# GpSimd result-scatter loop of the expert phase: a small scratch tile and a Pool memset beside the indirect DMAs

A Trainium2 kernel in raw Bass, reviewed for correctness before it was run.

## The reference

~~~python
import numpy as np
import jax
import jax.numpy as jnp
def _softmax(x, axis=-1):
    return jax.nn.softmax(x, axis=axis)
def _gelu(x):
    return jax.nn.gelu(x, approximate=True)
def _silu(x):
    return jax.nn.silu(x)
def _sigmoid(x):
    return jax.nn.sigmoid(x)
def _layernorm(x, axis=-1, eps=1e-05):
    m = jnp.mean(x, axis=axis, keepdims=True)
    v = jnp.var(x, axis=axis, keepdims=True)
    return (x - m) / jnp.sqrt(v + eps)
def _scatter_add(tgt, idx, src, axis=0):
    return tgt.at[idx].add(src)
def _segment_sum(src, seg, n):
    return jax.ops.segment_sum(src, seg, n)
kernel_name = 'mk_macaron_d1_jaxref_r8_d97eaf'
def setup_inputs(seed: int=0):
    np.random.seed(seed)
    _w = jnp.asarray
    def _L0_attn_setup():
        import jax, jax.numpy as jnp
        import numpy as np
        HIDDEN = 128
        TILE = 128
        key = jax.random.key(seed)
        ks = jax.random.split(key, 9)
        B, S, D = (2, 512, HIDDEN)
        s = 1.0 / np.sqrt(D)
        return {'batch': jax.random.normal(ks[0], (B, S, D), jnp.float32), 'Wq': jax.random.normal(ks[1], (D, D), jnp.float32) * s, 'bq': jax.random.normal(ks[2], (D,), jnp.float32) * 0.01, 'Wk': jax.random.normal(ks[3], (D, D), jnp.float32) * s, 'bk': jax.random.normal(ks[4], (D,), jnp.float32) * 0.01, 'Wv': jax.random.normal(ks[5], (D, D), jnp.float32) * s, 'bv': jax.random.normal(ks[6], (D,), jnp.float32) * 0.01, 'Wo': jax.random.normal(ks[7], (D, D), jnp.float32) * s, 'bo': jax.random.normal(ks[8], (D,), jnp.float32) * 0.01}
    _L0_attn_in = _L0_attn_setup()
    def _L0_ffn_setup():
        import jax, jax.numpy as jnp
        import numpy as np
        TOP_K = 2
        E = 8
        D = 128
        F = 256
        B, S = (2, 128)
        key = jax.random.key(seed)
        ks = jax.random.split(key, 8)
        sc = 0.02
        return {'x_bsD': jax.random.normal(ks[0], (B, S, D), dtype=jnp.float32), 'router_DE': jax.random.normal(ks[1], (D, E), dtype=jnp.float32) * sc, 'w_in_shared_FD': jax.random.normal(ks[2], (F, D), dtype=jnp.float32) * sc, 'w_out_shared_DF': jax.random.normal(ks[3], (D, F), dtype=jnp.float32) * sc, 'w_swiglu_FD': jax.random.normal(ks[4], (F, D), dtype=jnp.float32) * sc, 'w_in_eDF': jax.random.normal(ks[5], (E, D, F), dtype=jnp.float32) * sc, 'w_swiglu_eDF': jax.random.normal(ks[6], (E, D, F), dtype=jnp.float32) * sc, 'w_out_eFD': jax.random.normal(ks[7], (E, F, D), dtype=jnp.float32) * sc}
    _L0_ffn_in = _L0_ffn_setup()
    _d = {'L0_attn_batch': _L0_attn_in['batch'], 'L0_attn_Wq': _L0_attn_in['Wq'], 'L0_attn_bq': _L0_attn_in['bq'], 'L0_attn_Wk': _L0_attn_in['Wk'], 'L0_attn_bk': _L0_attn_in['bk'], 'L0_attn_Wv': _L0_attn_in['Wv'], 'L0_attn_bv': _L0_attn_in['bv'], 'L0_attn_Wo': _L0_attn_in['Wo'], 'L0_attn_bo': _L0_attn_in['bo'], 'L0_ffn_router_DE': _L0_ffn_in['router_DE'], 'L0_ffn_w_in_shared_FD': _L0_ffn_in['w_in_shared_FD'], 'L0_ffn_w_out_shared_DF': _L0_ffn_in['w_out_shared_DF'], 'L0_ffn_w_swiglu_FD': _L0_ffn_in['w_swiglu_FD'], 'L0_ffn_w_in_eDF': _L0_ffn_in['w_in_eDF'], 'L0_ffn_w_swiglu_eDF': _L0_ffn_in['w_swiglu_eDF'], 'L0_ffn_w_out_eFD': _L0_ffn_in['w_out_eFD']}
    _x0 = _d['L0_attn_batch']
    _d['L0_attn_batch'] = jax.random.normal(jax.random.fold_in(jax.random.key(seed), 1), (16, 512, 128), dtype=_x0.dtype)
    del _x0
    return _d
def reference(L0_attn_batch, L0_attn_Wq, L0_attn_bq, L0_attn_Wk, L0_attn_bk, L0_attn_Wv, L0_attn_bv, L0_attn_Wo, L0_attn_bo, L0_ffn_router_DE, L0_ffn_w_in_shared_FD, L0_ffn_w_out_shared_DF, L0_ffn_w_swiglu_FD, L0_ffn_w_in_eDF, L0_ffn_w_swiglu_eDF, L0_ffn_w_out_eFD):
    def _L0_attn_ref(batch, Wq, bq, Wk, bk, Wv, bv, Wo, bo):
        import jax, jax.numpy as jnp
        import numpy as np
        HIDDEN = 128
        TILE = 128
        B, S, D = batch.shape
        scale = 1.0 / np.sqrt(D)
        T = S // TILE
        q = batch @ Wq.T + bq
        k = batch @ Wk.T + bk
        v = batch @ Wv.T + bv
        k_t = k.reshape(B, T, TILE, D)
        v_t = v.reshape(B, T, TILE, D)
        scores = jnp.einsum('bqd,btkd->btqk', q, k_t) * scale
        w = jax.nn.softmax(scores, axis=-1)
        out = jnp.einsum('btqk,btkd->bqd', w, v_t)
        norm = w.sum(axis=-1).sum(axis=1)[..., None]
        out = out / (norm + 1e-06)
        return out @ Wo.T + bo
    def _L0_ffn_ref(x_bsD, router_DE, w_in_shared_FD, w_out_shared_DF, w_swiglu_FD, w_in_eDF, w_swiglu_eDF, w_out_eFD):
        import jax, jax.numpy as jnp
        import numpy as np
        TOP_K = 2
        E = 8
        D = 128
        F = 256
        B, S = (2, 128)
        b, s, d = x_bsD.shape
        x_aD = x_bsD.reshape(-1, d)
        a = x_aD.shape[0]
        scores_aE = x_aD @ router_DE
        topv_aK, topi_aK = jax.lax.top_k(scores_aE, TOP_K)
        masked_aE = jnp.full_like(scores_aE, -jnp.inf)
        masked_aE = masked_aE.at[jnp.arange(a)[:, None], topi_aK].set(topv_aK)
        gates_Ea = jax.nn.sigmoid(masked_aE.astype(jnp.float32)).astype(x_aD.dtype).T
        routed_in_EaD = x_aD[None, :, :] * gates_Ea[:, :, None]
        routed_in_EaD = jax.lax.stop_gradient(routed_in_EaD)
        mid_EaF = jnp.einsum('ead,edf->eaf', routed_in_EaD, w_in_eDF)
        sw_EaF = jnp.einsum('ead,edf->eaf', routed_in_EaD, w_swiglu_eDF)
        h_EaF = jax.nn.silu(mid_EaF) * sw_EaF
        out_EaD = jnp.einsum('eaf,efd->ead', h_EaF, w_out_eFD)
        shared_aF = jax.nn.silu(x_aD @ w_in_shared_FD.T) * (x_aD @ w_swiglu_FD.T)
        shared_out_aD = jax.lax.stop_gradient(shared_aF @ w_out_shared_DF.T)
        out_aD = shared_out_aD + jnp.sum(out_EaD, axis=0)
        return out_aD.reshape(b, s, d)
    x = L0_attn_batch
    x = x + 0.5 * _L0_ffn_ref(_layernorm(x, axis=-1), L0_ffn_router_DE, L0_ffn_w_in_shared_FD, L0_ffn_w_out_shared_DF, L0_ffn_w_swiglu_FD, L0_ffn_w_in_eDF, L0_ffn_w_swiglu_eDF, L0_ffn_w_out_eFD)
    x = x + _L0_attn_ref(_layernorm(x, axis=-1), L0_attn_Wq, L0_attn_bq, L0_attn_Wk, L0_attn_bk, L0_attn_Wv, L0_attn_bv, L0_attn_Wo, L0_attn_bo)
    x = x + 0.5 * _L0_ffn_ref(_layernorm(x, axis=-1), L0_ffn_router_DE, L0_ffn_w_in_shared_FD, L0_ffn_w_out_shared_DF, L0_ffn_w_swiglu_FD, L0_ffn_w_in_eDF, L0_ffn_w_swiglu_eDF, L0_ffn_w_out_eFD)
    return x
_drawn_inputs = setup_inputs
def setup_inputs(seed=0):
    import zlib
    import numpy as np
    out = dict(_drawn_inputs(seed))
    spreads = {}
    factors = {'L0_attn_bq': 8.0,
     'L0_attn_bk': 8.0,
     'L0_attn_bv': 5.242,
     'L0_attn_bo': 5.433,
     'L0_ffn_router_DE': 8.0,
     'L0_ffn_w_in_shared_FD': 6.836,
     'L0_ffn_w_out_shared_DF': 6.76,
     'L0_ffn_w_swiglu_FD': 6.826,
     'L0_ffn_w_in_eDF': 8.0,
     'L0_ffn_w_swiglu_eDF': 8.0,
     'L0_ffn_w_out_eFD': 8.0}
    for name, (base, spread) in spreads.items():
        noise = np.random.default_rng([zlib.crc32(name.encode()), seed]).standard_normal(out[name].shape)
        drawn = base * np.exp(spread * noise) if base else spread * noise
        out[name] = jnp.asarray(drawn.astype(out[name].dtype))
    for name, factor in factors.items():
        out[name] = (out[name] * factor).astype(out[name].dtype)
    return out
~~~

## The kernel before

This version passed the check below.

Parts that the change does not touch are left out, as marked.

~~~python
from contextlib import ExitStack
import concourse.bass as bass
from concourse import mybir
F32 = mybir.dt.float32
F32R = mybir.dt.float32r
BF16 = mybir.dt.bfloat16
I32 = mybir.dt.int32
U32 = mybir.dt.uint32
ACT = mybir.ActivationFunctionType
ALU = mybir.AluOpType
AXX = mybir.AxisListType.X
P = 128
BT = 4
TOPK = 2
EPS = 1e-5
ds = bass.ds
class Steps:
    def __init__(self, eng, sem, n=0):
        self.eng, self.sem, self.n = eng, sem, n
    def did(self, ins):
        ins.then_inc(self.sem, 1)
        self.n += 1
        return ins
    def mark(self):
        return self.sem, self.n
    def settle(self):
        self.eng.wait_ge(self.sem, self.n)
def macaron(nc, batch, wq, bq, wk, bk, wv, bv, wo, bo, router, w_in_sh, w_out_sh, w_sw_sh,
            w_in_e, w_sw_e, w_out_e, out):
    B, S, D = batch.shape
    E, _, F = w_in_e.shape
    N = B * S
    T = N // P
    NB = T // BT
    W = BT * P
    G = S // P
    FC = F // P
    assert D == P and S == W and FC == 2 and E == 8
    CAP = N + 2 * P
    SLOTS = 8
    XB = 10
    NT = TOPK * T // 2 + E - 1
    NW = -(-NT // SLOTS)
    NTAB = NW * SLOTS
    DUMMY = 8
    assert NTAB - TOPK * T // 2 <= DUMMY
    AT_DEST, AT_GATE = D, D + 1
    ROW = D + 2
    PADS = TOPK * N
    SCALE = float(D) ** -0.5
    SENT = BT * TOPK * 16
    RB = 4
    AB = 3
    YBUFS = 4
    EARLY = 3
    GROUPS = [(0, 1), (1, 4), (4, 8), (8, 12), (12, 16)]
    LAST_OF = {hi - 1: g for g, (lo, hi) in enumerate(GROUPS)}
    FIRST_OF = {lo: g for g, (lo, hi) in enumerate(GROUPS)}
    x_t = batch.rearrange("b (j p) d -> p (b j) d", p=P)
    out_t = out.rearrange("b (j p) d -> p (b j) d", p=P)
    pairs = nc.dram_tensor("pairs", [E * CAP + DUMMY * 2 * P, ROW], F32).ap()
    results = nc.dram_tensor("results", [PADS + (E + DUMMY) * 2 * P, D], F32).ap()
    results_t = results[0:PADS, :].rearrange("(k t p) d -> p k t d", k=TOPK, p=P)
    with ExitStack() as ctx:
        def sb(name, shape, dt=F32, mem=ctx):
            return mem.enter_context(nc.sbuf_tensor(name, shape, dt))
        def sem(name):
            return ctx.enter_context(nc.semaphore(name))
        def sems(name, n):
            return [sem(f"{name}{i}") for i in range(n)]
        bank = [ctx.enter_context(nc.psum_tensor(f"bank{i}", [P, 512], F32)) for i in range(8)]
        X = sb("X", [P, T, D])
        XTR = sb("XTR", [P, N])
        WE = sb("WE", [P, E * 4 * F], F32R)
        WOE = sb("WOE", [P, E * FC * D])
        SHH = sb("SHH", [P, 2 * F], F32R)
        SHL = sb("SHL", [P, 2 * F], F32R)
        WOS = sb("WOS", [P, FC, D])
        WT = sb("WT", [P, 3, D])
        RT = sb("RT", [P, E])
        bq_s = sb("bq_s", [P, 1])
        bk_s = sb("bk_s", [P, 1])
        bias2 = sb("bias2", [2, 2, D], F32R)
        one2 = sb("one2", [2, P], F32R)
        ident = sb("ident", [P, P])
        before = sb("before", [P, P], BF16)
        ones = sb("ones", [P, P], BF16)
        expert_no = sb("expert_no", [P, E])
        region = sb("region", [P, E])
        next_row = sb("next_row", [P, E])
        dest = sb("dest", [P, TOPK, T], I32)
        pad_rows = sb("pad_rows", [P, 2 * E, ROW])
        pad_at = sb("pad_at", [1, E], I32)
        eps_c = sb("eps_c", [P, 1])
        ints = sb("ints", [P, E * 2], I32)
        tile_no = sb("tile_no", [1, NTAB])
        places = sb("places", [1, SLOTS])
        upto = sb("upto", [1, E, E])
        tile_i = sb("tile_i", [1, NTAB], I32)
        expert_of = sb("expert_of", [1, NTAB])
        row_of = sb("row_of", [1, NTAB], I32)
        words_f = sb("words_f", [1, NW])
        words_of = sb("words_of", [1, NW], I32)
        tcnt = sb("tcnt", [1, 4, E])
        tcnt_i = sb("tcnt_i", [1, 2, E], I32)
        tee = sb("tee", [1, E, E])
        tot_t = sb("tot_t", [1, 3, NTAB])
        tbl_s = sb("tbl", [1, NTAB, E])
        SC = sb("SC", [P, BT, E])
        TOP = sb("TOP", [P, 2, BT, 8])
        TOPI = sb("TOPI", [P, BT, 8], U32)
        TNH = sb("TNH", [P, 2, BT, TOPK])
        HOT = sb("HOT", [P, BT, TOPK, E])
        HOTB = sb("HOTB", [P, BT, E], BF16)
        RANK = sb("RANK", [P, BT, E])
        PICK = sb("PICK", [P, BT, TOPK, E])
        POS = sb("POS", [P, RB, BT, TOPK], U32)
        vec = sem("vector_steps")
        act_s = sem("scalar_steps")
        pool_s = sem("pool_steps")
        k = dict((n, sem(n)) for n in (
            "router_loaded weights_loaded small_loaded bias_loaded prep_turned prep_split prep_folded prep_done consts "
            "table_done pads_known pads_written padded "
            "std1 stats1 normed xt_turned xt_copied xt_split scored topped gate_raw gated picked ranked "
            "rank_taken pay1 pay2 placed up0 up1 silu0 silu1 hid0 hid1 down shared_added xt_high weights_high "
            "xs_scaled xs_turned xs_high xs_low e_weights e_up0 e_up1 e_silu e_hid e_down e_out "
            "summed a_added a_stats a_log a_rstd a_shift a_normed a_turned a_copied q_made k_made v_made "
            "q_ready k_ready v_ready weighed updated r_stats r_log r_rstd kept_split combined").split())
        x_loaded = sems("x_loaded", len(GROUPS))
        y_loaded = sems("y_loaded", 2)
        yf_loaded = sems("yf_loaded", YBUFS)
        scattered1 = sems("scattered1_", RB)
        scattered2 = sems("scattered2_", AB)
        xs_loaded = sems("xs_loaded", XB)
        y_sent = sems("y_sent", XB)
        stored = sems("stored", 2)
        s_made = sems("s_made", BT)
        m_ready = sems("m_ready", BT)
        probs_ready = sems("probs_ready", BT)
        scaled = sems("scaled", 2)
        p_turned = sems("p_turned", BT)
        p_copied = sems("p_copied", BT)
        av_made = sems("av_made", BT)
        def x_block(b):
            return X[:, BT * b:BT * b + BT, :]
        def x_tile(b, j):
            return X[:, BT * b + j:BT * b + j + 1, :]
        def chunk(ap, j):
            return ap[:, j * P:(j + 1) * P]
        block = ctx.enter_context(nc.Block())
        vec_at = [0]
        def pe_rank(pe, n, to):
            pe.wait_ge(k["picked"], n + 1)
            if n:
                pe.wait_ge(k["rank_taken"], n)
            rk = to[:, 64:64 + BT * E]
            hot = HOTB[:, :, :].rearrange("p j e -> p (j e)")
            pe.matmul(rk, before[:, :], hot, start=True, stop=False)
            for s in range(1, BT):
                pe.matmul(rk[:, s * E:], ones[:, :], hot[:, 0:(BT - s) * E], start=False, stop=(s == BT - 1))
            tot = to[:, 64 + BT * E:64 + (BT + 1) * E]
            for j in range(BT):
                mm = pe.matmul(tot, ones[:, :], hot[:, j * E:(j + 1) * E], start=(j == 0), stop=(j == BT - 1))
            mm.then_inc(k["ranked"], 1)
        def pe_turn(pe, n, pay, to):
            pe.wait_ge(k["normed"], n + 1)
            for j in range(BT):
                mm = pe.transpose(chunk(to, j), pay[:, 0, j, 0:D], ident[:, :])
            mm.then_inc(k["xt_turned"], 1)
        def pe_score(pe, n, xt):
            pe.wait_ge(k["xt_copied"], n + 1)
            if n:
                pe.wait_ge(k["topped"], n)
            for j in range(BT):
                mm = pe.matmul(bank[1][:, j * E:(j + 1) * E], chunk(xt, j), RT[:, :], start=True, stop=True)
            mm.then_inc(k["scored"], 1)
        def dve_top(dve, st, n):
            dve.wait_ge(k["scored"], n + 1)
            st.did(dve.tensor_copy(SC[:, :, :].rearrange("p j e -> p (j e)"), bank[1][:, 0:BT * E]))
            st.settle()
            for j in range(BT):
                ins = dve.max(TOP[:, n % 2, j, :], SC[:, j, :])
            ins.then_inc(k["topped"], 1)
        def dve_pick(dve, st, n):
            dve.wait_ge(k["topped"], n + 1)
            for j in range(BT):
                ins = dve.max_index(TOPI[:, j, :], TOP[:, n % 2, j, :], SC[:, j, :])
            st.did(ins)
            st.settle()
            st.did(dve.tensor_tensor(HOT[:, :, :, :],
                                     TOPI[:, :, 0:TOPK].unsqueeze(3).to_broadcast([P, BT, TOPK, E]),
                                     expert_no[:, :].unsqueeze(1).unsqueeze(1).to_broadcast([P, BT, TOPK, E]),
                                     ALU.is_equal))
            st.settle()
            dve.tensor_tensor(HOTB[:, :, :], HOT[:, :, 0, :], HOT[:, :, 1, :], ALU.add).then_inc(k["picked"], 1)
        def dve_place(dve, st, n, buf, ranks):
            dve.wait_ge(k["ranked"], n + 1)
            st.did(dve.tensor_tensor(RANK[:, :, :], ranks[:, 64:64 + BT * E].rearrange("p (j e) -> p j e", e=E),
                                     next_row[:, :].unsqueeze(1).to_broadcast([P, BT, E]), ALU.add))
            st.settle()
            dve.tensor_tensor(next_row[:, :], ranks[:, 64 + BT * E:64 + (BT + 1) * E], next_row[:, :], ALU.add)\
                .then_inc(k["rank_taken"], 1)
            st.did(dve.tensor_tensor(PICK[:, :, :, :], HOT[:, :, :, :],
                                     RANK[:, :, :].unsqueeze(2).to_broadcast([P, BT, TOPK, E]), ALU.mult))
            st.settle()
            with nc.allow_low_precision(reason="row numbers: whole, below 2^24"):
                dve.tensor_reduce(POS[:, buf, :, :], PICK[:, :, :, :], AXX, ALU.add).then_inc(k["placed"], 1)
        def pool_scatter(pool, n, buf, pay, sent):
            pool.wait_ge(k["pay1"], n + 1)
            pool.wait_ge(k["gated"], n + 1)
            pool.wait_ge(k["placed"], n + 1)
            for j in range(BT):
                for c in range(TOPK):
                    pool.indirect_dma_start(pairs, bass.IndirectOffsetOnAxis(ap=POS[:, buf, j, c:c + 1], axis=0),
                                            pay[:, c, j, :], None).then_inc(sent, 16)
        def dve_table_ends(dve, st, ffn):
            dve.wait_ge(k["rank_taken"], NB * (ffn + 1))
            dve.tensor_copy(pad_at[:, :], next_row[0:1, :]).then_inc(k["pads_known"], 1)
            cnt, tiles, ends = tcnt[:, 0, :], tcnt[:, 1, :], tcnt[:, 2, :]
            st.did(dve.tensor_tensor(cnt, next_row[0:1, :], region[0:1, :], ALU.subtract))
            st.settle()
            st.did(dve.tensor_scalar(tcnt_i[:, 0, :], cnt, float(2 * P - 1), None, ALU.add))
            st.settle()
            st.did(dve.tensor_scalar(tcnt_i[:, 1, :], tcnt_i[:, 0, :], 8, None, ALU.arith_shift_right))
            st.settle()
            st.did(dve.tensor_copy(tiles, tcnt_i[:, 1, :]))
            st.settle()
            st.did(dve.tensor_tensor(tee[:, :, :], upto[:, :, :], tiles.unsqueeze(1).to_broadcast([1, E, E]), ALU.mult))
            st.settle()
            st.did(dve.tensor_reduce(ends, tee[:, :, :], AXX, ALU.add))
            st.settle()
        def dve_table_experts(dve, st):
            ends, ex = tcnt[:, 2, :], tot_t[:, 0, :]
            st.did(dve.tensor_tensor(tbl_s[:, :, :], tile_no[:, :].unsqueeze(2).to_broadcast([1, NTAB, E]),
                                     ends.unsqueeze(1).to_broadcast([1, NTAB, E]), ALU.is_ge))
            st.settle()
            st.did(dve.tensor_reduce(ex, tbl_s[:, :, :], AXX, ALU.add))
            st.settle()
        def dve_table_rows(dve, st):
            tbl, tiles = tbl_s[:, :, :], tcnt[:, 1, :]
            ex, gone, row = tot_t[:, 0, :], tot_t[:, 1, :], tot_t[:, 2, :]
            st.did(dve.tensor_tensor(tbl, tbl, tiles.unsqueeze(1).to_broadcast([1, NTAB, E]), ALU.mult))
            st.did(dve.tensor_scalar(expert_of[:, :], ex, float(E - 1), None, ALU.min))
            st.settle()
            st.did(dve.tensor_reduce(gone, tbl, AXX, ALU.add))
# ... lines 246 to 271 left out
        with ExitStack() as mem:
            PAY = sb("PAY1", [P, RB, TOPK, BT, ROW], mem=mem)
            XT1 = XTR[:, 0:RB * W].rearrange("p (r w) -> p r w", r=RB)
            XTH = sb("XTH1", [P, RB, W], F32R, mem=mem)
            XTL = sb("XTL1", [P, RB, W], F32R, mem=mem)
            SSG = sb("SSG1", [P, FC, W], mem=mem)
            HID = sb("HID1", [P, 3, FC * W], mem=mem)
# ... lines 279 to 281 left out
            SHT = sb("SHT", [P, 2 * F], mem=mem)
# ... lines 283 to 287 left out
            ST = sb("ST1", [P, T, 6], mem=mem)
            MV = sb("MV1", [P, T, 2], mem=mem)
            SD = sb("SD1", [P, T], mem=mem)
            RST = sb("RST1", [P, T], mem=mem)
# ... lines 292 to 588 left out
                def fold_weights():
                    pe.wait_ge(k["bias_loaded"], 6 * 16)
                    pe.wait_ge(k["prep_split"], 1)
                    pe.matmul(bank[5][:, 0:D], wqo[:, 2, :], WT[:, 2, :], start=True, stop=True)
                    pe.matmul(bank[5][0:2, D:2 * D], bv2[:, :], WT[:, 2, :], start=True, stop=True)\
                      .then_inc(k["prep_folded"], 1)
                pe.wait_ge(pool_s, 5)
                for i in range(-2, NB + 3):
                    if 0 <= i < NB:
                        if i == 0:
                            pe.wait_ge(k["prep_done"], 2)
                        pe_rank(pe, i, bank[7])
                    if 0 <= i - 3 < NB:
                        down(i - 3)
                    if 0 <= i - 1 < NB:
                        up(i - 1, 1)
                    if 0 <= i + 1 < NB:
                        if i + 1 == 0:
                            pe.wait_ge(k["router_loaded"], 16)
                        pe_score(pe, i + 1, XT1[:, (i + 1) % RB, :])
                    if 0 <= i < NB:
                        up(i, 0)
                    if 0 <= i + 2 < NB:
                        turn(i + 2)
                    if i == -1:
                        turn_weights()
                    if i == 0:
                        fold_weights()
        def pe_shared(pe, lo, hi, KH, KL, HID):
            for i in range(lo - 1, hi):
                if i + 1 < hi:
                    b = i + 1
                    for c in range(FC):
                        pe.wait_ge(k["kept_split"], b + 1)
                        pe.wait_ge(k[f"hid{c}"], NB + b)
                        for g in range(2):
                            ps = bank[2 + 2 * c + g]
                            w = slice(g * F + c * P, g * F + (c + 1) * P)
                            pe.matmul(ps[:, :], SHL[:, w], KH[:, b % 2, :], start=True, stop=False)
                            pe.matmul(ps[:, :], SHH[:, w], KL[:, b % 2, :], start=False, stop=False)
                            mm = pe.matmul(ps[:, :], SHH[:, w], KH[:, b % 2, :], start=False, stop=True)
                        mm.then_inc(k[f"up{c}"], 1)
                if i >= lo:
                    pe.wait_ge(k["hid0"], NB + i + 1)
                    pe.wait_ge(k["hid1"], NB + i + 1)
                    pe.wait_ge(k["shared_added"], NB + i)
                    for j in range(BT):
                        for c in range(FC):
                            mm = pe.matmul(chunk(bank[6], j), HID[:, i % 2, c * W + j * P:c * W + (j + 1) * P], WOS[:, c, :],
                                           start=(c == 0), stop=(c == FC - 1))
                    mm.then_inc(k["down"], 1)
        def act_kept_high(act, b, lo, KH):
            act.wait_ge(k["xt_copied"], NB + b + 1)
            if b >= lo + 2:
                act.wait_ge(k["up1"], NB + b - 1)
            act.activation(KH[:, b % 2, :], XTR[:, W * b:W * (b + 1)], ACT.Copy).then_inc(k["xt_high"], 1)
        def act_shared(act, lo, hi, KH, SSG):
            for i in range(lo - 2, hi - 1):
                if lo + 2 <= i + 2 < hi:
                    act_kept_high(act, i + 2, lo, KH)
                if i + 1 >= lo:
                    for c in range(FC):
                        act.wait_ge(k[f"up{c}"], NB + i + 2)
                        act.activation(SSG[:, c, :], bank[2 + 2 * c][:, :], ACT.Silu).then_inc(k[f"silu{c}"], 1)
        def dve_shared_step(dve, i, lo, hi, KH, KL, SSG, HID):
            if lo <= i + 2 < hi:
                b = i + 2
                dve.wait_ge(k["xt_high"], NB + b + 1)
                dve.tensor_tensor(KL[:, b % 2, :], XTR[:, W * b:W * (b + 1)], KH[:, b % 2, :].bitcast(F32),
                                  ALU.subtract).then_inc(k["kept_split"], 1)
            if lo <= i + 1 < hi:
                b = i + 1
                for c in range(FC):
                    dve.wait_ge(k[f"silu{c}"], NB + b + 1)
                    dve.tensor_tensor(HID[:, b % 2, c * W:(c + 1) * W], bank[3 + 2 * c][:, :], SSG[:, c, :], ALU.mult)\
                       .then_inc(k[f"hid{c}"], 1)
            if lo <= i < hi:
                dve.wait_ge(k["down"], NB + i + 1)
                dve.scalar_tensor_tensor(out=x_block(i), in0=bank[6][:, :].rearrange("p (j d) -> p j d", d=D),
                                         scalar=0.5, in1=x_block(i), op0=ALU.mult, op1=ALU.add)\
                   .then_inc(k["shared_added"], 1)
        def experts(ffn):
            done = NT * ffn
            with ExitStack() as own:
                mem = ctx if ffn else own
                XS = sb(f"XS{ffn}", [P, XB, 2, ROW], mem=mem)
                YO = sb(f"YO{ffn}", [P, XB, 2, D], mem=mem)
                XG = sb(f"XG{ffn}", [P, 2, 2, D], mem=mem)
                XSH = sb(f"XSH{ffn}", [P, 2, 2 * P], F32R, mem=mem)
                XSL = sb(f"XSL{ffn}", [P, 2, 2 * P], F32R, mem=mem)
                WX = sb(f"WX{ffn}", [P, 2, 2, 2 * F], F32R, mem=mem)
                SG = sb(f"SG{ffn}", [P, 2, FC * 2 * P], mem=mem)
                HT = sb(f"HT{ffn}", [P, 2, FC * 2 * P], mem=mem)
                def slot(i):
                    return (done + i) % XB
                def turns(i):
                    return (done + i) // XB
                class Numbers:
                    def __init__(self, eng, name):
                        self.eng = eng
                        self.words = [eng.alloc_register(f"{name}_word{ffn}_{i}") for i in range(2)]
                        self.numbers = [eng.alloc_register(f"{name}_expert{ffn}_{i}") for i in range(4)]
                    def load_word(self, r):
                        self.eng.reg_load(self.words[r % 2], words_of[0:1, r:r + 1])
                    def unpack(self, i):
                        n = self.numbers[i % 4]
                        self.eng.reg_alu(n, self.words[i // SLOTS % 2], 3 * (i % SLOTS), ALU.logical_shift_right)
                        self.eng.reg_alu(n, n, E - 1, ALU.bitwise_and)
                    def ahead(self, i):
                        if i % SLOTS == 0:
                            self.load_word(i // SLOTS)
                        self.unpack(i)
                    def expert(self, i):
                        return self.eng.snap(self.numbers[i % 4], min_val=0, max_val=E - 1)
                @block.vector
                def _(dve):
                    dve.wait_ge(k["table_done"], ffn + 1)
                    no = Numbers(dve, "dve")
                    def weights(i):
                        e = no.expert(i)
                        dve.tensor_copy(WX[:, i % 2, :, :].rearrange("p h f -> p (h f)"),
                                        WE[:, ds(e * 4 * F, 4 * F)]).then_inc(k["e_weights"], 1)
                    no.ahead(0)
                    dve.wait_ge(xs_loaded[slot(0)], 16 * (turns(0) + 1))
                    weights(0)
                    for i in range(-2, NT):
                        if 0 <= i:
                            dve.wait_ge(k["e_silu"], done + i + 1)
                            dve.wait_ge(k["e_up1"], done + i + 1)
                            dve.tensor_tensor(HT[:, i % 2, :], bank[4 + i % 2][:, :], SG[:, i % 2, :], ALU.mult)\
                               .then_inc(k["e_hid"], 1)
                        if i + 3 < NT:
                            no.ahead(i + 3)
                        if i + 2 < NT:
                            dve.wait_ge(k["xs_high"], done + i + 3)
                            dve.tensor_tensor(XSL[:, i % 2, :], bank[i % 2][:, 0:2 * P], XSH[:, i % 2, :].bitcast(F32),
                                              ALU.subtract).then_inc(k["xs_low"], 1)
                            if i + 2:
                                weights(i + 2)
                        elif ffn and i == NT - 2:
                            dve_shared_step(dve, EARLY - 2, EARLY, NB, KH, KL, None, None)
                @block.gpsimd
                def _(pool):
                    for i in range(NT):
                        u = slot(i)
                        pool.wait_ge(k["e_out"], done + i + 1)
                        for j in range(2):
                            pool.indirect_dma_start(
                                results, bass.IndirectOffsetOnAxis(ap=XS[:, u, j, AT_DEST:AT_DEST + 1].bitcast(U32), axis=0),
                                YO[:, u, j, :], None).then_inc(y_sent[u], 16)
                @block.sync
                def _(sp):
                    rows = [sp.alloc_register(f"row{ffn}_{i}") for i in range(SLOTS)]
                    sp.wait_ge(k["table_done"], ffn + 1)
                    for r in range(NW):
                        sp.reg_load(rows, row_of[0:1, r * SLOTS:(r + 1) * SLOTS])
                        if r == 0:
                            sp.wait_ge(k["shared_added"], NB + EARLY if ffn else NB)
                            sent = scattered2 if ffn else scattered1
                            for n, s in enumerate(sent):
                                sp.wait_ge(s, SENT * len(range(n, NB, len(sent))))
                        for u in range(min(SLOTS, NT - r * SLOTS)):
                            row = sp.snap(rows[u], min_val=0, max_val=E * CAP + (DUMMY - 1) * 2 * P)
                            i = r * SLOTS + u
                            if turns(i):
                                sp.wait_ge(y_sent[slot(i)], 32 * turns(i))
                            sp.dma_start(XS[:, slot(i), :, :], pairs[ds(row, 2 * P), :].rearrange("(j p) r -> p j r", p=P))\
                                .then_inc(xs_loaded[slot(i)], 16)
                @block.scalar
                def _(act):
                    def scale(i, j):
                        if j == 0:
                            act.wait_ge(xs_loaded[slot(i)], 16 * (turns(i) + 1))
                        act.activation(XG[:, i % 2, j, :], XS[:, slot(i), j, 0:D], ACT.Copy,
                                       scale=XS[:, slot(i), j, AT_GATE:AT_GATE + 1]).then_inc(k["xs_scaled"], 1)
                    def high(i):
                        act.wait_ge(k["xs_turned"], done + i + 1)
                        act.activation(XSH[:, i % 2, :], bank[i % 2][:, 0:2 * P], ACT.Copy).then_inc(k["xs_high"], 1)
                    def send(i):
                        act.wait_ge(k["e_down"], done + i + 1)
                        if turns(i):
                            act.wait_ge(y_sent[slot(i)], 32 * turns(i))
                        act.activation(YO[:, slot(i), :, :].rearrange("p j d -> p (j d)"), bank[6 + i % 2][:, 0:2 * D],
                                       ACT.Copy, scale=0.5).then_inc(k["e_out"], 1)
                    scale(0, 0)
                    scale(0, 1)
                    for i in range(-2, NT + 1):
                        if 0 <= i < NT:
                            act.wait_ge(k["e_up0"], done + i + 1)
                            act.activation(SG[:, i % 2, :], bank[2 + i % 2][:, :], ACT.Silu).then_inc(k["e_silu"], 1)
                        if i + 3 < NT:
                            scale(i + 3, 0)
                        if i + 2 < NT:
                            high(i + 2)
                        elif ffn and i < NT:
                            act_kept_high(act, EARLY + i + 2 - NT, EARLY, KH)
                        if i + 3 < NT:
                            scale(i + 3, 1)
                        if 0 <= i - 1 < NT:
                            send(i - 1)
                @block.tensor
                def _(pe):
                    pe.wait_ge(k["table_done"], ffn + 1)
                    no = Numbers(pe, "pe")
                    def up(i):
                        hi, lo = XSH[:, i % 2, :], XSL[:, i % 2, :]
                        pe.wait_ge(k["xs_low"], done + i + 1)
                        pe.wait_ge(k["e_weights"], done + i + 1)
                        for g in range(2):
                            for c in range(FC):
                                w = slice(g * F + c * P, g * F + (c + 1) * P)
                                ps = bank[2 + 2 * g + i % 2][:, c * 2 * P:(c + 1) * 2 * P]
                                pe.matmul(ps, WX[:, i % 2, 1, w], hi, start=True, stop=False)
                                pe.matmul(ps, WX[:, i % 2, 0, w], lo, start=False, stop=False)
                                mm = pe.matmul(ps, WX[:, i % 2, 0, w], hi, start=False, stop=True)
                            mm.then_inc(k[f"e_up{g}"], 1)
                    def turn(i):
                        pe.wait_ge(k["xs_scaled"], 2 * (done + i) + 2)
                        for j in range(2):
                            mm = pe.transpose(chunk(bank[i % 2], j), XG[:, i % 2, j, :], ident[:, :])
                        mm.then_inc(k["xs_turned"], 1)
                    def down(i):
                        e = no.expert(i)
                        pe.wait_ge(k["e_hid"], done + i + 1)
                        if i >= 2:
                            pe.wait_ge(k["e_out"], done + i - 1)
                        for j in range(2):
                            for c in range(FC):
                                mm = pe.matmul(chunk(bank[6 + i % 2], j),
                                               HT[:, i % 2, (2 * c + j) * P:(2 * c + j + 1) * P],
                                               WOE[:, ds(e * FC * D + c * D, D)], start=(c == 0), stop=(c == FC - 1))
                        mm.then_inc(k["e_down"], 1)
                    no.ahead(0)
                    for i in range(-2, NT + 1):
                        if 0 <= i < NT:
                            up(i)
                            if i + 1 < NT:
                                no.ahead(i + 1)
                        if i + 2 < NT:
                            turn(i + 2)
                        if 0 <= i - 1 < NT:
                            down(i - 1)
        experts(0)
        with ExitStack() as mem:
            PAY = sb("PAY2", [P, AB, TOPK, BT, ROW], mem=mem)
            Y2 = sb("Y2", [P, 2, TOPK, BT, D], mem=mem)
            AN = sb("AN", [P, 2, BT, D], mem=mem)
            AXT = sb("AXT", [P, 2, W], mem=mem)
            QT = sb("QT", [P, 2, W], mem=mem)
            KT = sb("KT", [P, 2, W], mem=mem)
            V = sb("V", [P, 2, G, D], mem=mem)
            PR = sb("PR", [P, 2, BT, W], mem=mem)
            PT = sb("PT", [P, 2, W], mem=mem)
            NM = sb("NM", [P, 2, BT, G], mem=mem)
            SUM = sb("SUM", [P, 2, BT, G], mem=mem)
            WR = sb("WR", [P, BT, G], mem=mem)
            WS = sb("WS", [P, BT, G], mem=mem)
            WN = sb("WN", [P, BT, 1], mem=mem)
            WG = sb("WG", [P, BT, G], mem=mem)
            SA = sb("SA", [P, BT, 6], mem=mem)
            MA = sb("MA", [P, 4, BT, 2], mem=mem)
            LA = sb("LA", [P, BT], mem=mem)
            RA = sb("RA", [P, 4, BT], mem=mem)
            NA = sb("NA", [P, 4, BT], mem=mem)
            SR = sb("SR", [P, BT, 6], mem=mem)
            MR = sb("MR", [P, 4, BT, 2], mem=mem)
            LR = sb("LR", [P, BT], mem=mem)
            RR = sb("RR", [P, 4, BT], mem=mem)
            GE = sb("GE", [P, 2, BT, TOPK], mem=mem)
            KH = sb("KHa", [P, EARLY, W], F32R, mem=mem)
            KL = sb("KLa", [P, EARLY, W], F32R, mem=mem)
            SSG = sb("SSGa", [P, FC, W], mem=mem)
            EARLY_BANKS = ((4, 5), (0, 6))
            HID = Y2[:, :, :, :, :].rearrange("p b c j d -> p b (c j d)")
            @block.sync
            def _(sp):
                for u, s in enumerate(y_sent):
                    sp.wait_ge(s, 32 * len(range(u, NT, XB)))
                for b in range(NB):
                    if b >= 2:
                        sp.wait_ge(k["a_added"], b - 1)
                    for c in range(TOPK):
                        sp.dma_start(Y2[:, b % 2, c, :, :], results_t[:, c, BT * b:BT * b + BT, :])\
                            .then_inc(y_loaded[b % 2], 16)
                sp_pad(sp, 1)
            @block.gpsimd
            def _(pool):
                def total(b):
                    pool.wait_ge(y_loaded[b % 2], 32 * (b // 2 + 1))
                    pool.tensor_tensor(Y2[:, b % 2, 0, :, :], Y2[:, b % 2, 0, :, :], Y2[:, b % 2, 1, :, :], ALU.add)\
                        .then_inc(k["summed"], 1)
                def added(b):
                    pool.wait_ge(k["summed"], b + 1)
                    pool.tensor_tensor(x_block(b), x_block(b), Y2[:, b % 2, 0, :, :], ALU.add)\
                        .then_inc(k["a_added"], 1)
                def second(b, h):
                    half = slice(h * BT // 2, (h + 1) * BT // 2)
                    if h == 0:
                        pool.wait_ge(k["normed"], NB + b + 1)
                        pool.tensor_copy(PAY[:, b % AB, :, :, AT_DEST:AT_DEST + 1].bitcast(I32),
                                         dest[:, :, BT * b:BT * b + BT].unsqueeze(3))
# ... lines 890 to 1308 left out
        KH = sb("KHf", [P, 2, W], F32R)
        KL = sb("KLf", [P, 2, W], F32R)
        experts(1)
        with ExitStack() as mem:
            YF = sb("YF", [P, YBUFS, TOPK, BT, D], mem=mem)
            SSG = sb("SSGf", [P, FC, W], mem=mem)
            HID = sb("HIDf", [P, 2, FC * W], mem=mem)
# ... lines 1316 to 1357 left out
_INS = ["L0_attn_batch", "L0_attn_Wq", "L0_attn_bq", "L0_attn_Wk", "L0_attn_bk", "L0_attn_Wv", "L0_attn_bv",
        "L0_attn_Wo", "L0_attn_bo", "L0_ffn_router_DE", "L0_ffn_w_in_shared_FD", "L0_ffn_w_out_shared_DF",
        "L0_ffn_w_swiglu_FD", "L0_ffn_w_in_eDF", "L0_ffn_w_swiglu_eDF", "L0_ffn_w_out_eFD"]
def kernel(**inputs):
# ... lines 1362 to 1366 left out
    for name in _INS:
        a = np.ascontiguousarray(inputs[name])
        arrays[name] = a
        args.append(nc.dram_tensor(name, a.shape, mybir.dt.from_np(a.dtype), kind="ExternalInput").ap())
    shape = arrays["L0_attn_batch"].shape
    args.append(nc.dram_tensor("out", shape, F32, kind="ExternalOutput").ap())
# ... lines 1373 to 1376 left out
~~~

## The change

Each expert tile sends its 256 result rows to `results` with two indirect DMAs issued from GpSimd. The change puts a short Pool instruction, a memset of a 16-column scratch tile named `breath`, after each of those DMAs, so that the scatters are spaced rather than issued back to back. The scratch tile carries no data, and the arithmetic and the semaphore protocol of the kernel stay as they were.

~~~diff
--- before.py
+++ after.py
@@ -91,8 +91,9 @@
         dest = sb("dest", [P, TOPK, T], I32)
         pad_rows = sb("pad_rows", [P, 2 * E, ROW])
         pad_at = sb("pad_at", [1, E], I32)
         eps_c = sb("eps_c", [P, 1])
+        breath = sb("breath", [P, 16])
         ints = sb("ints", [P, E * 2], I32)
         tile_no = sb("tile_no", [1, NTAB])
         places = sb("places", [1, SLOTS])
         upto = sb("upto", [1, E, E])
@@ -735,8 +736,9 @@
                         for j in range(2):
                             pool.indirect_dma_start(
                                 results, bass.IndirectOffsetOnAxis(ap=XS[:, u, j, AT_DEST:AT_DEST + 1].bitcast(U32), axis=0),
                                 YO[:, u, j, :], None).then_inc(y_sent[u], 16)
+                            pool.memset(breath[:, :], 0.0)
                 @block.sync
                 def _(sp):
                     rows = [sp.alloc_register(f"row{ffn}_{i}") for i in range(SLOTS)]
                     sp.wait_ge(k["table_done"], ffn + 1)
~~~

## The check

The check is the build for the chip, then a run in the instruction-level simulator with its race detector on. The run must end, and the outputs must be finite and agree with the reference within bounds. The ways it can end:

A. it passes
B. a data race: two accesses to the same memory (SBUF, PSUM or DRAM) that nothing orders, a PSUM bank conflict among them
C. a semaphore race: a wait that different increments can meet, or an increment or clear that is not ordered with a wait and can change what the wait sees
D. deadlock or hang: instructions wait on each other for ever, whether the build finds the cycle, the simulator stops, or the run times out
E. NaN or inf turns up in an output or on the way
F. wrong values: finite, but they differ from the reference by more than the check allows
G. a read of memory that was never written or still holds another tile's data, or an access out of bounds
H. the build refuses the kernel: no space, an operand or instruction that the hardware rules do not allow, or a check of the builder such as low-precision accumulation
I. the chip stops the program with an error

## The review, before the run

**Who touches `breath`.** The only access is `pool.memset(breath[:, :], 0.0)`, issued from GpSimd inside `experts(ffn)`. With T = 64, NT is 71, so it runs 2 × 71 = 142 times per expert phase and 284 times in all. No engine or DMA reads the tile. It is entered on `ctx`, so its bytes are never handed to a phase-local tile. No cross-engine conflict on it is possible.

**Memset after memset (least trusted place).** Successive memsets write the same 64 bytes per partition with no semaphore between them. The intervening `pool.wait_ge(k["e_out"], done + i + 1)` depends on ScalarE and says nothing about an earlier memset. Only Pool program order orders them.
- The Trainium skill's GPSIMD reference warns that consecutive Pool instructions are not a barrier between Q7 cores. The hazard it names is reading partitions that another core wrote.
- Here every memset covers the same 128 partitions, so core k rewrites its own 16 partitions in its own order. The value is always 0.0.
- This is write-after-write on one in-order engine, with no read-after-write. The kernel's `settle()` calls and self-waits such as `pool.wait_ge(k["summed"], b + 1)` protect same-engine reads of fresh results.
- A detector that demands a semaphore even for same-engine write-after-write would object here. The visible code contains no plain SBUF example that settles that question.

**Semaphores.** `.then_inc(y_sent[u], 16)` stays attached to the indirect DMA, and the memset carries no increment. Each tile still adds 2 × 16 = 32 to `y_sent[slot]`. That matches `32 * turns(i)` in the SP and ScalarE waits and `32 * len(range(u, NT, XB))` at the phase end. `e_out` still rises once per tile, against `done + i + 1`.

**Buffers in flight.** The scatter reads `YO[:, u, j, :]` and the destination column of `XS[:, u, j, ...]`. ScalarE rewrites `YO` and SP rewrites `XS` only after `y_sent`. A slower Pool delays those reuses and cannot break them.

**Deadlock.** The memset waits on nothing. Pool reaches every later `wait_ge` in the same order as before, so no new cycle can form. Contention for the port shared with VectorE costs time only.

**SBUF space.** `[P, 16]` F32 costs 64 bytes per partition. The Trainium skill's SBUF page gives about 208 KiB usable, or 212,992 bytes.
- With each tile rounded up to 32 bytes, the permanent tiles come to about 131,456 before the change.
- The last phase adds 43,168 for `experts(1)`, 8,192 for `KHf` and `KLf`, and 28,672 for `YF`, `SSGf` and `HIDf`. The total is about 211,488, leaving roughly 1,500.
- The attention phase adds 79,264, for about 210,720, leaving roughly 2,270.
- The first phase's visible tiles reach about 185,500, but some of its allocations are left out.
- The addition fits the two phases that can be counted. The first has about 27 KB for its unseen tiles.

**Operand rules.** A GpSimd memset of an F32 SBUF tile at partition 0 is legal and involves no PSUM. The 64-byte shift of later tiles keeps 4-byte alignment. The indirect DMA's offset operand and its `bitcast(U32)` are unchanged.

**Values and initialisation.** No operand of any matmul, activation or DMA changes. `breath` is written and never read, so it can bring in neither NaN nor stale data. Output rows, gates and the final combine are as in the version that passed.

The remaining doubt is how strictly same-engine rewrites are judged. In-order writes by one engine with no reader should be accepted.

Chances: A 70%, B 20%, C 1%, D 2%, E 0.5%, F 1.5%, G 0.5%, H 4%, I 0.5%.

Forecast: A

## The result

The version failed with a data race.

~~~text
RaceCondition: Single-core race (core 0)
WRITE(breath) without proper synchronization with prior op WRITE(breath) which is Pool instruction #164, but this WRITE is only synchronized with Pool instructions through #50.
Prior Instruction I-3791 :  PL Memset out=[dt.float32@breath_set:[[16, 128], [1, 16]]] mode=Const constant=0 
Current Instruction I-3795 :  PL Memset out=[dt.float32@breath_set:[[16, 128], [1, 16]]] mode=Const constant=0 
~~~

## The repair

A later version passed the same check. Against the failing version:

~~~diff
--- before.py
+++ after.py
@@ -86,19 +86,19 @@
         before = sb("before", [P, P], BF16)
         ones = sb("ones", [P, P], BF16)
         expert_no = sb("expert_no", [P, E])
         region = sb("region", [P, E])
         next_row = sb("next_row", [P, E])
         dest = sb("dest", [P, TOPK, T], I32)
         pad_rows = sb("pad_rows", [P, 2 * E, ROW])
         pad_at = sb("pad_at", [1, E], I32)
         eps_c = sb("eps_c", [P, 1])
-        breath = sb("breath", [P, 16])
+        spare_p = sb("spare_p", [P, 16])
         ints = sb("ints", [P, E * 2], I32)
         tile_no = sb("tile_no", [1, NTAB])
         places = sb("places", [1, SLOTS])
         upto = sb("upto", [1, E, E])
         tile_i = sb("tile_i", [1, NTAB], I32)
         expert_of = sb("expert_of", [1, NTAB])
         row_of = sb("row_of", [1, NTAB], I32)
         words_f = sb("words_f", [1, NW])
         words_of = sb("words_of", [1, NW], I32)
@@ -118,19 +118,19 @@
         POS = sb("POS", [P, RB, BT, TOPK], U32)
         vec = sem("vector_steps")
         act_s = sem("scalar_steps")
         pool_s = sem("pool_steps")
         k = dict((n, sem(n)) for n in (
             "router_loaded weights_loaded small_loaded bias_loaded prep_turned prep_split prep_folded prep_done consts "
             "table_done pads_known pads_written padded "
             "std1 stats1 normed xt_turned xt_copied xt_split scored topped gate_raw gated picked ranked "
             "rank_taken pay1 pay2 placed up0 up1 silu0 silu1 hid0 hid1 down shared_added xt_high weights_high "
-            "xs_scaled xs_turned xs_high xs_low e_weights e_up0 e_up1 e_silu e_hid e_down e_out "
+            "rested xs_scaled xs_turned xs_high xs_low e_weights e_up0 e_up1 e_silu e_hid e_down e_out "
             "summed a_added a_stats a_log a_rstd a_shift a_normed a_turned a_copied q_made k_made v_made "
             "q_ready k_ready v_ready weighed updated r_stats r_log r_rstd kept_split combined").split())
         x_loaded = sems("x_loaded", len(GROUPS))
         y_loaded = sems("y_loaded", 2)
         yf_loaded = sems("yf_loaded", YBUFS)
         scattered1 = sems("scattered1_", RB)
         scattered2 = sems("scattered2_", AB)
         xs_loaded = sems("xs_loaded", XB)
         y_sent = sems("y_sent", XB)
@@ -731,19 +731,21 @@
                 @block.gpsimd
                 def _(pool):
                     for i in range(NT):
                         u = slot(i)
                         pool.wait_ge(k["e_out"], done + i + 1)
                         for j in range(2):
                             pool.indirect_dma_start(
                                 results, bass.IndirectOffsetOnAxis(ap=XS[:, u, j, AT_DEST:AT_DEST + 1].bitcast(U32), axis=0),
                                 YO[:, u, j, :], None).then_inc(y_sent[u], 16)
-                            pool.memset(breath[:, :], 0.0)
+                            if done + i + j:
+                                pool.wait_ge(k["rested"], 2 * (done + i) + j)
+                            pool.memset(spare_p[:, :], 0.0).then_inc(k["rested"], 1)
                 @block.sync
                 def _(sp):
                     rows = [sp.alloc_register(f"row{ffn}_{i}") for i in range(SLOTS)]
                     sp.wait_ge(k["table_done"], ffn + 1)
                     for r in range(NW):
                         sp.reg_load(rows, row_of[0:1, r * SLOTS:(r + 1) * SLOTS])
                         if r == 0:
                             sp.wait_ge(k["shared_added"], NB + EARLY if ffn else NB)
                             sent = scattered2 if ffn else scattered1
~~~

## Which parts matter

Each of these was run through the same check:

- only the part of the repair at lines 127 to 127 (from `"xs_scaled xs_turned xs_high xs_low e_weights e_up0 e_up1 e_silu e_hid`) of the failing version: failed with a data race, as before

## Why

The fault is one added line: `pool.memset(breath[:, :], 0.0)`, inside `for j in range(2):`. Every execution writes the whole of the same tile. The message shows this: both memsets have `out=[dt.float32@breath_set:[[16, 128], [1, 16]]]`, which is 128 partitions by 16 columns. The memset carries no `.then_inc`, so no increment of its own marks its completion, and no wait in the loop covers it.

Take one tile of the loop.
- Pool waits for `k["e_out"]`, issues the first indirect DMA and starts the first memset.
- It then issues the second indirect DMA and starts the second memset. Nothing between the two memsets waits.
- From one tile to the next, the only wait is `pool.wait_ge(k["e_out"], done + i + 1)`. ScalarE increments that semaphore after writing `YO`, and this says nothing about the preceding memset.
- The scatters' `y_sent` increments belong to the DMAs. Pool does not wait on them in this loop.

The detector states the gap in instruction numbers. The earlier memset is `Pool instruction #164`, while the later one "is only synchronized with Pool instructions through #50". So program order on Pool does not count as synchronization here. Nothing that Pool had waited for moved the known point past #50. Two writes to the same bytes with no known order are reported as a race, even with no reader and with the same constant.

Two lines of the repair work together. `.then_inc(k["rested"], 1)` makes each memset signal its completion, and `pool.wait_ge(k["rested"], 2 * (done + i) + j)` makes the next one wait for it. The number is exact. Before the memset at (i, j), the current phase has issued 2i + j memsets. Earlier phases have issued 2 × done, since `done = NT * ffn`. The wait is therefore met only when every earlier memset has finished. The largest wait is 2 × 141 + 1 = 283, ahead of the last of 284 memsets. Pool alone increments `rested`, so no other increment can satisfy a wait early.

Adding `rested` to the semaphore names only makes the other two lines possible. That part alone was run and failed with a data race as before. The rename from `breath` to `spare_p` changes no access. The guard `if done + i + j:` only skips a wait for zero. Neither the rename nor the guard was run alone, and nor was the wait and increment without them.

The repair gives real ordering: each memset starts after its predecessor has completed. It does not correct a wrong value, because nobody reads the tile and every write is 0.0. Removing the memset also removes the conflict, and that is the version before the change, which passed.

The evidence leaves some things open. The message does not name the phase or the wait that gave the known point #50. A different repair that gives each memset its own columns was not run.

## On a chip

Most likely only the checker objects: every memset writes 0.0 to the same partitions and nothing reads the tile, so any interleaving leaves the same bytes. This rests on the code and on the Trainium skill's GPSIMD reference, by which each Q7 core serves its own 16 partitions and the measured hazard is reading partitions that another core wrote. No run on a chip is shown.

## The review in hindsight

The review named the cause but chose another letter. It marked "Memset after memset" as the least trusted place, said "Only Pool program order orders them", and put B at 20%.

The step that went wrong is "In-order writes by one engine with no reader should be accepted". It rested on reading the `settle()` calls as guards that "protect same-engine reads of fresh results". That left it assumed, unchecked, that rewrites are judged more leniently.

`dve_place` speaks against that reading. There `RANK` is computed from `next_row`, `st.settle()` follows, and the next instruction overwrites `next_row` without reading `RANK`. That wait therefore stands between a read and a rewrite on one engine, although the later `PICK` needs it as well. So a visible line did bear on the question that the review called unsettled, without settling it: it is a read followed by a rewrite, not two writes. A kernel that waits on its own engine's semaphore this often gives little ground for trusting program order for a rewrite with neither an increment nor a wait.

Nothing contradicts the rest: the repaired version keeps the `y_sent` and `e_out` counts and a scratch tile of the same size, and it passed.

## What to carry to other kernels

When an instruction is added only to take up time, treat its destination as a real buffer: a scratch tile rewritten in a loop needs an order between its own writes. This race detector does not accept program order on one engine for two Pool writes to the same SBUF bytes, even with no reader and a constant value. Give the instruction an increment and make the next one wait for the count of all earlier ones, over every trip and phase. Declaring the semaphore alone changes nothing.
